# A change to a kernel

A Trainium2 kernel in Tile. Each change is traced through the code before it is run; then its result is given, and at the end why.

## The inputs

From the reference program:

~~~python
kernel_name = 'mk_adj_ffn_d2_adj_256_067d38'
~~~

The reference program's inputs, by name, type and shape:

~~~text
x: float32 [64, 256, 256]
adj: int32 [256, 256]
L0_gnn_W: float32 [256, 256]
L0_gnn_a: float32 [128]
L0_ffn_weight: float32 [256, 256]
L0_ffn_bias: float32 [256]
L1_gnn_W: float32 [256, 256]
L1_gnn_a: float32 [512, 1]
L1_ffn_router_w: float32 [8, 256]
L1_ffn_w1: float32 [8, 256, 256]
L1_ffn_b1: float32 [8, 256]
L1_ffn_w2: float32 [8, 256, 256]
L1_ffn_b2: float32 [8, 256]
~~~

## The kernel

This version passes the check below.

~~~python
from contextlib import ExitStack
import concourse.bass as bass
import concourse.tile as tile
from concourse import mybir
from concourse._compat import with_exitstack
from concourse.masks import make_identity
F32 = mybir.dt.float32
I32 = mybir.dt.int32
AF = mybir.ActivationFunctionType
ALU = mybir.AluOpType
AX = mybir.AxisListType
P = 128
SLOT_ENGINES = [mybir.EngineType.SP, mybir.EngineType.PE, mybir.EngineType.DVE]
AFTER = mybir.DependencyInfo(mybir.DependencyClass.Sync, mybir.DependencyReason.DATA)
def rows_to_all(ap: bass.AP, n: int) -> bass.AP:
    return bass.AP(tensor=ap.tensor, offset=ap.offset, ap=[[0, P], [1, n]])
@with_exitstack
def kernel_body(
    ctx: ExitStack,
    tc: tile.TileContext,
    x: bass.AP,
    adj: bass.AP,
    w0: bass.AP,
    a0: bass.AP,
    wf: bass.AP,
    bf: bass.AP,
    w1g: bass.AP,
    a1g: bass.AP,
    router: bass.AP,
    w1: bass.AP,
    b1: bass.AP,
    w2: bass.AP,
    b2: bass.AP,
    out: bass.AP,
):
    nc = tc.nc
    B, N, D = x.shape
    E = router.shape[0]
    H = 4
    HD = D // H
    KT = D // P
    NT = N // P
    EPS = 1e-5
    SLOPE0, SLOPE1 = 0.2, 0.01
    GROUPS = ((4,) * 6, (4,) * 6, (4, 4, 4), (2, 1, 1))
    HELD = 8
    assert sum(map(sum, GROUPS)) == B
    NTC = max(map(max, GROUPS)) * NT
    SLOTS = 2 * NTC + 2 * (E - 1)
    ROW = D + 2
    YPAD = 2 * 2 * E * P
    TICKS = 3
    const = ctx.enter_context(tc.tile_pool(name="const", bufs=1))
    io = ctx.enter_context(tc.tile_pool(name="io", bufs=2))
    work = ctx.enter_context(tc.tile_pool(name="work", bufs=2))
    small = ctx.enter_context(tc.tile_pool(name="small", bufs=4))
    keep = ctx.enter_context(tc.tile_pool(name="keep", bufs=1))
    psum = ctx.enter_context(tc.tile_pool(name="psum", bufs=2, space=bass.MemoryType.PSUM))
    x_rows = x.rearrange("b n d -> (b n) d")
    out_rows = out.rearrange("b n d -> (b n) d")
    def load_batch(b):
        t = io.tile([P, NT, D], F32, tag="xin", name=f"xin_{b}", bufs=6)
        nc.sync.dma_start(
            out=t, in_=x_rows[b * N : (b + 1) * N, :].rearrange("(t p) d -> p t d", p=P)
        )
        return t
    AHEAD = 3
    xin = {0: load_batch(0)}
    ident = const.tile([P, P], F32, tag="ident", name="ident")
    make_identity(nc, ident)
    ones = const.tile([P, P], F32, tag="ones", name="ones")
    nc.vector.memset(ones, 1.0)
    mean_w = const.tile([P, P], F32, tag="mean_w", name="mean_w")
    nc.vector.memset(mean_w, 1.0 / D)
    mhalf = const.tile([P, NT], F32, tag="mhalf", name="mhalf")
    nc.vector.memset(mhalf, -0.5)
    adj_i = work.tile([P, NT, N], adj.dtype, tag="z", name="adj_i", bufs=6)
    nc.scalar.dma_start(out=adj_i, in_=adj.rearrange("(t p) j -> p t j", p=P))
    masks = []
    for layer, op in enumerate((ALU.is_gt, ALU.not_equal)):
        mf = work.tile([P, NT, N], F32, tag="xT", name=f"maskf{layer}", bufs=4)
        nc.vector.tensor_scalar(mf, adj_i, 0.0, None, op0=op)
        pm = psum.tile([P, NT, N], F32, tag="tr", name="pm")
        for t in range(NT):
            for j in range(NT):
                nc.tensor.transpose(
                    pm[:, j, t * P : (t + 1) * P], mf[:, t, j * P : (j + 1) * P], ident
                )
        m = const.tile([P, NT, N], F32, tag=f"mask{layer}", name=f"mask{layer}")
        nc.vector.tensor_copy(m, pm)
        masks.append(m)
    def center(w, cols):
        pc = psum.tile([P, cols], F32, tag="mm", name="pc", bufs=3)
        for k in range(KT):
            nc.tensor.matmul(pc, mean_w, w[:, k, :], start=(k == 0), stop=(k == KT - 1))
        for k in range(KT):
            nc.vector.tensor_sub(w[:, k, :], w[:, k, :], pc)
    def gnn_weights(w, a, heads, slope, name):
        d = D // heads
        wx = const.tile([P, KT, heads, d + 3], F32, tag=name, name=name)
        for k in range(KT):
            nc.sync.dma_start(
                out=wx[:, k, :, :d],
                in_=w[k * P : (k + 1) * P, :].rearrange("p (h d) -> p h d", h=heads),
            )
        av = work.tile([P, 2, d], F32, tag="e", name=name + "_a")
        nc.scalar.dma_start(out=av.rearrange("p s d -> p (s d)"), in_=rows_to_all(a, 2 * d))
        prod = work.tile([P, heads, d], F32, tag="hp", name=name + "_p")
        for k in range(KT):
            for s, c in ((0, d + 1), (1, d)):
                nc.vector.tensor_mul(
                    prod, wx[:, k, :, :d], av[:, s : s + 1, :].to_broadcast([P, heads, d])
                )
                nc.vector.tensor_reduce(wx[:, k, :, c : c + 1], prod, AX.X, ALU.add)
            nc.vector.tensor_scalar(
                wx[:, k, :, d + 1 : d + 2], wx[:, k, :, d + 1 : d + 2], 1.0 - slope, None,
                op0=ALU.mult,
            )
            nc.vector.tensor_scalar(
                wx[:, k, :, d + 2 : d + 3], wx[:, k, :, d : d + 1], slope - 1.0, None,
                op0=ALU.mult,
            )
        flat = wx.rearrange("p k h c -> p k (h c)")
        center(flat, heads * (d + 3))
        return flat
    wx0 = gnn_weights(w0, a0, H, SLOPE0, "wx0")
    wx1 = gnn_weights(w1g, a1g, 1, SLOPE1, "wx1")
    wf_in = work.tile([P, KT, D], F32, tag="xT", name="wf_in", bufs=4)
    xin.update({b: load_batch(b) for b in range(1, AHEAD)})
    nc.scalar.dma_start(out=wf_in, in_=wf.rearrange("(t p) i -> p t i", p=P))
    wfT = const.tile([P, KT, D], F32, tag="wfT", name="wfT")
    pw = psum.tile([P, KT, D], F32, tag="tr", name="pw")
    for t in range(KT):
        for k in range(KT):
            nc.tensor.transpose(
                pw[:, k, t * P : (t + 1) * P], wf_in[:, t, k * P : (k + 1) * P], ident
            )
    nc.vector.tensor_copy(wfT, pw)
    center(wfT, D)
    bias_f = const.tile([P, D], F32, tag="bias_f", name="bias_f")
    nc.scalar.dma_start(out=bias_f, in_=rows_to_all(bf, D))
    nc.vector.tensor_scalar(bias_f, bias_f, -1.0, None, op0=ALU.add)
    r_in = work.tile([E, D], F32, tag="x1b", name="r_in")
    nc.scalar.dma_start(out=r_in, in_=router)
    rT = const.tile([P, KT, E], F32, tag="rT", name="rT")
    pr = psum.tile([P, KT, E], F32, tag="tr", name="pr")
    for k in range(KT):
        nc.tensor.transpose(pr[:, k, :], r_in[:, k * P : (k + 1) * P], ident[:E, :E])
    nc.vector.tensor_copy(rT, pr)
    C_B1, WROW = KT * D, KT * D + 64
    WBUFS = 8
    wpack = tc.dram_tile([E, P, WROW], F32, name="wpack")
    w2s = const.tile([P, E, KT * D], F32, tag="w2s", name="w2s")
    b2s = const.tile([P, E, D], F32, tag="b2s", name="b2s")
    def pack_expert(e):
        wt = io.tile([P, WROW], F32, tag="we", name=f"wt_{e}", bufs=WBUFS)
        nc.vector.memset(wt[:, C_B1:], 0.0)
        nc.sync.dma_start(
            out=wt[:, :C_B1].rearrange("p (k f) -> p k f", k=KT),
            in_=w1[e].rearrange("(k p) f -> p k f", p=P),
        )
        nc.sync.dma_start(
            out=wt[:, C_B1 : C_B1 + KT], in_=b1[e].rearrange("(t p) -> p t", p=P)
        )
        nc.sync.dma_start(
            out=w2s[:, e, :].rearrange("p (k f) -> p k f", k=KT),
            in_=w2[e].rearrange("(k p) f -> p k f", p=P),
        )
        nc.sync.dma_start(out=b2s[:, e, :], in_=rows_to_all(b2[e], D))
        nc.sync.dma_start(out=wpack[e], in_=wt)
    caps = [sum(g) * NT + 1 for g in GROUPS]
    xs_d = [
        tc.dram_tile([(E * cap + E) * P, ROW], F32, name=f"xs_{g}")
        for g, cap in enumerate(caps)
    ]
    y_d = [
        tc.dram_tile([YPAD + 2 * sum(n) * N, D], F32, name=f"y_{g}") for g, n in enumerate(GROUPS)
    ]
    base_d = [tc.dram_tile([sum(n) * N, D], F32, name=f"base_{g}") for g, n in enumerate(GROUPS)]
    held = {}
    fill = const.tile([P, E, ROW], F32, tag="fill", name="fill")
    nc.gpsimd.memset(fill, 0.0)
    nc.vector.memset(fill[:, :, D : D + 1], -1.0)
    nc.gpsimd.iota(
        fill[:, :, D + 1 : D + 2], pattern=[[2 * P, E], [1, 1]], base=0, channel_multiplier=2,
        allow_small_or_imprecise_dtypes=True,
    )
    def fill_spare():
        for xs, cap in zip(xs_d, caps):
            nc.sync.dma_start(
                out=xs[E * cap * P :, :].rearrange("(t p) c -> p t c", p=P), in_=fill
            )
        nc.vector.tensor_scalar(
            fill[:, :, D + 1 : D + 2], fill[:, :, D + 1 : D + 2], 2.0 * E * P, None, op0=ALU.add
        )
    setup = [lambda e=e: pack_expert(e) for e in range(E)] + [fill_spare]
    tri = const.tile([P, P], F32, tag="tri", name="tri")
    nc.gpsimd.memset(tri, 1.0)
    nc.gpsimd.affine_select(
        out=tri, in_=tri, pattern=[[1, P]], base=0, channel_multiplier=-1,
        compare_op=ALU.is_gt, fill=0.0,
    )
    def iota(shape, pattern, base, by_partition, name):
        t = const.tile([P] + shape, F32, tag=name, name=name)
        nc.gpsimd.iota(
            t, pattern=pattern, base=base, channel_multiplier=by_partition,
            allow_small_or_imprecise_dtypes=True,
        )
        return t
    em8 = iota([E], [[1, E]], -E, 0, "em8")
    jrow = iota([SLOTS], [[1, SLOTS]], 0, 0, "jrow")
    tok2 = iota([NTC], [[2 * P, NTC]], 0, 2, "tok2")
    part = iota([1], [[1, 1]], 0, 1, "part")
    region = []
    for g, cap in enumerate(caps):
        region.append(iota([E], [[cap, E]], 0, 0, f"region{g}"))
    scan_mask = const.tile([P, E, NTC], F32, tag="scan_mask", name="scan_mask")
    nc.vector.memset(scan_mask, 1.0)
    nc.vector.memset(scan_mask[:, :, 0:1], 0.0)
    def norm_stats(src):
        stats = small.tile([P, NT, 6], F32, tag="stats", name="stats")
        mv = small.tile([P, NT, 2], F32, tag="mv", name="mv", bufs=6)
        for t in range(NT):
            nc.vector.bn_stats(stats[:, t, :], src[:, t, :])
            nc.vector.bn_aggr(mv[:, t, :], stats[:, t, :])
        rstd = small.tile([P, NT], F32, tag="rstd", name="rstd", bufs=8)
        nc.gpsimd.tensor_scalar_add(rstd, mv[:, :, 1], EPS)
        nc.gpsimd.tensor_tensor(rstd, rstd, mhalf, ALU.pow)
        return mv, rstd
    def transposed(src):
        pt = psum.tile([P, KT, N], F32, tag="tr", name="pt")
        for t in range(NT):
            for k in range(KT):
                nc.tensor.transpose(
                    pt[:, k, t * P : (t + 1) * P], src[:, t, k * P : (k + 1) * P], ident
                )
        dst = work.tile([P, KT, N], F32, tag="xT", name="xT", bufs=4)
        nc.scalar.copy(dst, pt)
        return dst
    def projected(xT, wx, heads, rstd):
        d = D // heads
        pqs = []
        for t in range(NT):
            pq = psum.tile([P, heads, d + 3], F32, tag="mm", name="pq", bufs=3)
            for k in range(KT):
                nc.tensor.matmul(
                    pq.rearrange("p h c -> p (h c)"), xT[:, k, t * P : (t + 1) * P], wx[:, k, :],
                    start=(k == 0), stop=(k == KT - 1),
                )
            pqs.append(pq)
        q = work.tile([P, NT, heads, d + 3], F32, tag=f"q{heads}", name="q",
                       bufs=3 if heads > 1 else 2)
        for t, pq in enumerate(pqs):
            nc.scalar.activation(
                q[:, t, :, d:], pq[:, :, d:], AF.Exp, scale=rstd[:, t : t + 1]
            )
        for t, pq in enumerate(pqs):
            nc.vector.scalar_tensor_tensor(
                q[:, t, :, :d], pq[:, :, :d], rstd[:, t : t + 1],
                q[:, t, :, d : d + 1].to_broadcast([P, heads, d]), op0=ALU.mult, op1=ALU.mult,
            )
        return q
    def attention(q, heads, mask):
        d = D // heads
        probs = []
        for h0 in range(0, heads, 2):
            hs = range(h0, min(h0 + 2, heads))
            pd = psum.tile([P, len(hs), N], F32, tag="pd", name="pd", bufs=1)
            for i, h in enumerate(hs):
                for t in range(NT):
                    nc.tensor.transpose(
                        pd[:, i, t * P : (t + 1) * P],
                        q[:, t, h, d + 1 : d + 2].to_broadcast([P, P]), ident,
                    )
            for i, h in enumerate(hs):
                z = work.tile([P, NT, N], F32, tag="z", name="z", bufs=6)
                for j in range(NT):
                    nc.vector.scalar_tensor_tensor(
                        z[:, j, :], pd[:, i, :], q[:, j, h, d + 2 : d + 3], mask[:, j, :],
                        op0=ALU.max, op1=ALU.mult,
                    )
                probs.append(z)
            yield
        pvs = []
        for t in range(NT):
            pv = psum.tile([P, heads, d + 1], F32, tag="mm", name="pv", bufs=3)
            for h, z in enumerate(probs):
                for j in range(NT):
                    nc.tensor.matmul(
                        pv[:, h, :], z[:, j, t * P : (t + 1) * P], q[:, j, h, : d + 1],
                        start=(j == 0), stop=(j == NT - 1),
                    )
            pvs.append(pv)
        rinv = small.tile([P, NT, heads], F32, tag=f"rinv{heads}", name="rinv")
        for t, pv in enumerate(pvs):
            nc.vector.reciprocal(rinv[:, t, :, None], pv[:, :, d : d + 1])
        return pvs, rinv
    def batch_layers(b, g, r0, c0, xng, lg):
        x0 = xin.pop(b)
        if b + AHEAD < B:
            xin[b + AHEAD] = load_batch(b + AHEAD)
        _, rstd = norm_stats(x0)
        xT = transposed(x0)
        yield
        q = projected(xT, wx0, H, rstd)
        yield
        pvs, rinv = yield from attention(q, H, masks[0])
        hp = work.tile([P, NT, D], F32, tag="hp", name="hp")
        for t, pv in enumerate(pvs):
            nc.vector.tensor_tensor(
                hp[:, t, :].rearrange("p (h d) -> p h d", h=H), pv[:, :, :HD],
                rinv[:, t, :, None].to_broadcast([P, H, HD]), ALU.mult,
            )
        ex = work.tile([P, NT, D], F32, tag="e", name="e")
        nc.scalar.activation(ex, hp, AF.Exp)
        yield
        x1 = work.tile([P, NT, D], F32, tag="x1", name="x1", bufs=2)
        nc.vector.scalar_tensor_tensor(x1, hp, 0.0, x0, op0=ALU.max, op1=ALU.add)
        nc.vector.scalar_tensor_tensor(x1, ex, 1.0, x1, op0=ALU.min, op1=ALU.add)
        _, rstd = norm_stats(x1)
        yield
        xT = transposed(x1)
        x1b = work.tile([P, NT, D], F32, tag="x1b", name="x1b")
        nc.gpsimd.tensor_add(x1b, x1, bias_f[:, None, :].to_broadcast([P, NT, D]))
        yield
        pf = psum.tile([P, NT, D], F32, tag="mm", name="pf", bufs=3)
        for t in range(NT):
            for k in range(KT):
                nc.tensor.matmul(
                    pf[:, t, :], xT[:, k, t * P : (t + 1) * P], wfT[:, k, :],
                    start=(k == 0), stop=(k == KT - 1),
                )
        x2 = work.tile([P, NT, D], F32, tag="x2", name="x2", bufs=4)
        for t in range(NT):
            nc.vector.scalar_tensor_tensor(
                x2[:, t, :], pf[:, t, :], rstd[:, t : t + 1], x1b[:, t, :],
                op0=ALU.mult, op1=ALU.add,
            )
        yield
        _, rstd = norm_stats(x2)
        yield
        xT = transposed(x2)
        yield
        q = projected(xT, wx1, 1, rstd)
        yield
        pvs, rinv = yield from attention(q, 1, masks[1])
        rel = work.tile([P, NT, D], F32, tag="rel", name="rel")
        for t, pv in enumerate(pvs):
            nc.scalar.activation(
                rel[:, t, :], pv[:, 0, :D], AF.Relu, scale=rinv[:, t, :]
            )
        nc.gpsimd.tensor_add(x2, x2, rel)
        yield
        mv, rstd = norm_stats(x2)
        yield
        xe = keep.tile([P, NT, ROW], F32, tag="xng", name="xng", bufs=XNG)
        xn = xe[:, :, :D]
        for t in range(NT):
            nc.vector.tensor_scalar(
                xn[:, t, :], x2[:, t, :], mv[:, t, 0:1], rstd[:, t : t + 1],
                op0=ALU.subtract, op1=ALU.mult,
            )
        xng.append(xe)
        yield
        xT = transposed(xn)
        if b < B - HELD:
            nc.gpsimd.tensor_add(x2, x2, xn)
            nc.sync.dma_start(
                out=base_d[g][r0 * P : (r0 + NT) * P, :].rearrange("(t p) d -> p t d", p=P),
                in_=x2,
            )
        else:
            base = keep.tile([P, NT, D], F32, tag="base", name="base", bufs=HELD)
            nc.gpsimd.tensor_add(base, x2, xn)
            held[b] = base
        yield
        pl = psum.tile([P, NT, E], F32, tag="mm", name="pl", bufs=3)
        for t in range(NT):
            for k in range(KT):
                nc.tensor.matmul(
                    pl[:, t, :], xT[:, k, t * P : (t + 1) * P], rT[:, k, :],
                    start=(k == 0), stop=(k == KT - 1),
                )
        nc.vector.tensor_copy(lg[:, c0 : c0 + NT, :], pl)
    XNG = max(map(max, GROUPS)) + 3
    def whole(out, in_, name):
        big = 1.5 * 2.0**23
        nc.vector.tensor_scalar(out, in_, big, None, op0=ALU.add)
        nc.vector.tensor_scalar(out, out, -big, None, op0=ALU.add)
    def dispatch(g, c, nt, done, n, first, last, xng, lg, state):
        rt = lambda shape, name, bufs=1, dt=F32: keep.tile(
            [P] + shape, dt, tag=name, name=f"{name}_{g}_{c}", bufs=bufs
        )
        vec, tt = nc.vector, nc.vector.tensor_tensor
        emb = em8[:, None, :].to_broadcast([P, nt, E])
        ohs, tops, lcur = [], [], lg
        for k in range(2):
            top = rt([nt], f"top{k}")
            vec.tensor_reduce(top, lcur, AX.X, ALU.max)
            eq = rt([nt, E], "eq")
            tt(eq, lcur, top[:, :, None].to_broadcast([P, nt, E]), ALU.is_equal)
            tt(eq, eq, emb, ALU.mult)
            least = rt([nt], f"least{k}")
            vec.tensor_reduce(least, eq, AX.X, ALU.min)
            oh = rt([nt, E], f"oh{k}")
            tt(oh, emb, least[:, :, None].to_broadcast([P, nt, E]), ALU.is_equal)
            if k == 0:
                for i, xe in enumerate(xng):
                    vec.tensor_scalar(
                        xe[:, :, D : D + 1], least[:, i * NT : (i + 1) * NT, None], float(E), None,
                        op0=ALU.add,
                    )
                    vec.tensor_scalar(
                        xe[:, :, D + 1 : D + 2], tok2[:, i * NT : (i + 1) * NT, None],
                        float(YPAD + 2 * P * done), None, op0=ALU.add,
                    )
                l2 = rt([nt, E], "l2")
                vec.scalar_tensor_tensor(l2, oh, -3.0e38, lg, op0=ALU.mult, op1=ALU.add)
                lcur = l2
            ohs.append(oh)
            tops.append(top)
        m = rt([E, nt], "m")
        tt(m.rearrange("p e t -> p t e"), ohs[0], ohs[1], ALU.add)
        mf = m.rearrange("p e t -> p (e t)")
        pp = psum.tile([P, 2, E, nt], F32, tag="pd", name="pp", bufs=1)
        nc.tensor.matmul(pp[:, 0].rearrange("p e t -> p (e t)"), tri, mf, start=True, stop=True)
        nc.tensor.matmul(pp[:, 1].rearrange("p e t -> p (e t)"), ones, mf, start=True, stop=True)
        both = rt([2, E, nt], "both")
        vec.tensor_copy(both, pp)
        pre, tot = both[:, 0], both[:, 1]
        yield
        ed = rt([nt], "ed")
        tt(ed, tops[1], tops[0], ALU.subtract)
        nc.scalar.activation(ed, ed, AF.Exp)
        run = rt([E, nt], "run")
        if nt == NTC:
            vec.tensor_tensor_scan(
                run.rearrange("p e t -> p (e t)"), scan_mask.rearrange("p e t -> p (e t)"),
                both[:, 1].rearrange("p e t -> p (e t)"), 0.0, ALU.mult, ALU.add,
            )
        else:
            for e in range(E):
                vec.tensor_tensor_scan(
                    run[:, e, :], ones[:, :nt], tot[:, e, :], 0.0, ALU.mult, ALU.add
                )
        tt(pre, pre, tot, ALU.subtract)
        tt(pre, pre, run, ALU.add)
        rows, used = state
        at = rt([E], "at")
        vec.scalar_tensor_tensor(at, region[g], float(P), rows, op0=ALU.mult, op1=ALU.add)
        tt(pre, pre, at[:, :, None].to_broadcast([P, E, nt]), ALU.add)
        tt(rows[:, :, None], rows[:, :, None], run[:, :, nt - 1 : nt], ALU.add)
        wts = rt([2, nt], f"wts_{g}_{c}")
        vec.tensor_scalar(wts[:, 0], ed, 1.0, None, op0=ALU.add)
        vec.reciprocal(wts[:, 0], wts[:, 0])
        tt(wts[:, 1], ed, wts[:, 0], ALU.mult)
        posf = rt([2, nt], "posf")
        for k in range(2):
            tt(ohs[k], ohs[k], pre.rearrange("p e t -> p t e"), ALU.mult)
            vec.tensor_reduce(posf[:, k], ohs[k], AX.X, ALU.add)
        pos = rt([2, nt], "pos", 2, I32)
        vec.tensor_copy(pos, posf)
        if last:
            tt(at, at, run[:, :, nt - 1], ALU.add)
            pads = rt([E], "pads", 1, I32)
            tt(pads, at, part.to_broadcast([P, E]), ALU.add)
        else:
            pads = None
        yield
        full = rt([E], "full")
        vec.tensor_scalar(
            full, rows, 1.0 / P, (127.0 / P if last else 0.0) - 127.0 / 256.0,
            op0=ALU.mult, op1=ALU.add,
        )
        whole(full, full, "full")
        wait = rt([E], "wait")
        tt(wait, full, used, ALU.subtract)
        ends = rt([E], "ends")
        vec.tensor_tensor_scan(ends, ones[:, :E], wait, 0.0, ALU.mult, ALU.add)
        start = rt([E], "start")
        tt(start, ends, wait, ALU.subtract)
        shift = rt([E + 1], "shift")
        tt(shift[:, :E], region[g], used, ALU.add)
        tt(shift[:, :E], shift[:, :E], start, ALU.subtract)
        vec.tensor_scalar(
            shift[:, E : E + 1], ends[:, E - 1 : E], -1.0, float(E * caps[g]),
            op0=ALU.mult, op1=ALU.add,
        )
        past = rt([n, E + 1], "past")
        jb = jrow[:, :n, None].to_broadcast([P, n, E])
        tt(past[:, :, 1:], ends[:, None, :].to_broadcast([P, n, E]), jb, ALU.is_le)
        vec.memset(past[:, :, 0:1], 1.0)
        ef = rt([n], "ef", 2)
        vec.tensor_reduce(ef, past[:, :, 1:], AX.X, ALU.add)
        vec.tensor_scalar(ef, ef, float(E - 1), None, op0=ALU.min)
        mine = rt([n, E + 1], "mine")
        tt(mine[:, :, :E], past[:, :, :E], past[:, :, 1:], ALU.subtract)
        vec.tensor_copy(mine[:, :, E : E + 1], past[:, :, E : E + 1])
        tt(mine, mine, shift[:, None, :].to_broadcast([P, n, E + 1]), ALU.mult)
        tile_of = rt([n], "tile_of")
        vec.tensor_reduce(tile_of, mine, AX.X, ALU.add)
        ids = rt([2, n], "ids", 2, I32)
        vec.tensor_copy(ids[:, 0], ef)
        tt(ids[:, 1], tile_of, jrow[:, :n], ALU.add)
        took = rt([E], "took")
        vec.tensor_scalar(took, start, -1.0, float(n), op0=ALU.mult, op1=ALU.add)
        vec.scalar_tensor_tensor(took, took, 0.0, wait, op0=ALU.max, op1=ALU.min)
        tt(used, used, took, ALU.add)
        return pos, wts, ids, ef, pads
    def send(g, xe, at):
        d = nc.gpsimd.indirect_dma_start(
            out=xs_d[g][: E * caps[g] * P, :],
            out_offset=bass.IndirectOffsetOnAxis(ap=at, axis=0),
            in_=xe, in_offset=None,
        )
        tc.declare_no_dep(
            d.ins, group=f"rows{g}", reason="sent rows are all different, and none is in a full tile"
        )
        tc.add_to_no_dep_group(f"rows{g}", d.ins)
        sent[g].append(d.ins.name)
    sent = [[] for _ in GROUPS]
    returned = [[] for _ in GROUPS]
    CHUNK = 8
    FETCH = 4
    last_on = {}
    experts = {}
    def load_experts(g, ids, j, n):
        why = "counts of at most E (E - 1 at most), and a tile of the regions or a spare one"
        with ExitStack() as order:
            for ins in last_on.values():
                order.enter_context(tc.issue_after(ins))
            _, es = nc.values_load_multi_w_load_instructions(
                ids[0:1, 0, j : j + n], engines=SLOT_ENGINES, min_val=0, max_val=E - 1,
                skip_runtime_bounds_check_because=why,
            )
            _, ts = nc.values_load_multi_w_load_instructions(
                ids[0:1, 1, j : j + n], engines=SLOT_ENGINES[:1], min_val=0,
                max_val=E * caps[g] + E - 1, skip_runtime_bounds_check_because=why,
            )
        return list(zip(es, ts))
    def slot(g, j, n, ids, ef, regs, needs):
        if j % CHUNK == 0:
            regs[:] = load_experts(g, ids, j, min(CHUNK, n - j))
        e, t = regs[j % CHUNK]
        we = io.tile([P, WROW], F32, tag="we", name="we", bufs=WBUFS)
        nc.sync.dma_start(
            out=we, in_=wpack[bass.ds(e, 1), :, :].rearrange("e p c -> (e p) c")
        )
        xr = io.tile([P, ROW], F32, tag="xr", name="xr", bufs=WBUFS)
        load = nc.sync.dma_start(
            out=xr,
            in_=xs_d[g].rearrange("(t p) c -> t p c", p=P)[bass.ds(t, 1), :, :].rearrange(
                "t p c -> (t p) c"
            ),
        )
        last_on["SP"] = load.ins
        tc.add_to_no_dep_group(f"rows{g}", load.ins)
        for name in needs:
            tc.add_manual_dep(load.ins, name, AFTER, reason="any sent row may lie in the slot")
        for _ in range(FETCH):
            yield
        px = psum.tile([P, KT, P], F32, tag="tr", name="px")
        for k in range(KT):
            nc.tensor.transpose(px[:, k, :], xr[:, k * P : (k + 1) * P], ident)
        xT = work.tile([P, KT, P], F32, tag="sT", name="sT", bufs=4)
        nc.scalar.copy(xT, px)
        yield
        ph = psum.tile([P, KT, P], F32, tag="sl", name="ph")
        for f in range(KT):
            for k in range(KT):
                nc.tensor.matmul(
                    ph[:, f, :], we[:, k * D + f * P : k * D + (f + 1) * P], xT[:, k, :],
                    start=(k == 0), stop=(k == KT - 1),
                )
        hT = work.tile([P, KT, P], F32, tag="hT", name="hT", bufs=4)
        for f in range(KT):
            nc.scalar.activation(
                hT[:, f, :], ph[:, f, :], AF.Gelu, bias=we[:, C_B1 + f : C_B1 + f + 1]
            )
        yield
        py = psum.tile([P, D], F32, tag="sl", name="py")
        for f in range(KT):
            mm = nc.tensor.matmul(
                py, hT[:, f, :],
                w2s[:, bass.ds(e, 1), f * D : (f + 1) * D].rearrange("p e c -> p (e c)"),
                start=(f == 0), stop=(f == KT - 1),
            )
        last_on["PE"] = mm.ins
        y = io.tile([P, D], F32, tag="y", name="y", bufs=5)
        add = nc.vector.tensor_add(
            y, py, b2s[:, bass.ds(e, 1), :].rearrange("p e c -> p (e c)")
        )
        last_on["DVE"] = add.ins
        to = small.tile([P, 1], I32, tag="to", name="to", bufs=8)
        nc.vector.scalar_tensor_tensor(
            to, xr[:, D : D + 1], ef[:, j : j + 1], xr[:, D + 1 : D + 2],
            op0=ALU.not_equal, op1=ALU.add,
        )
        yield
        d = nc.gpsimd.indirect_dma_start(
            out=y_d[g][:, :], out_offset=bass.IndirectOffsetOnAxis(ap=to, axis=0),
            in_=y, in_offset=None,
        )
        tc.declare_no_dep(d.ins, group=f"y{g}", reason="every sent row has a row of Y of its own")
        tc.add_to_no_dep_group(f"y{g}", d.ins)
        returned[g].append(d.ins.name)
    def combine(g, row0, t, wts, i):
        b = (row0 + t * P) // N
        if b < B - HELD:
            o = io.tile([P, D], F32, tag="o", name="o", bufs=5)
            nc.sync.dma_start(out=o, in_=base_d[g][t * P : (t + 1) * P, :])
        else:
            o = held[b][:, t % NT, :]
        yk = io.tile([P, 2, D], F32, tag="yk", name="yk", bufs=4)
        load = nc.sync.dma_start(
            out=yk,
            in_=y_d[g][YPAD + 2 * t * P : YPAD + 2 * (t + 1) * P, :].rearrange(
                "(p k) d -> p k d", k=2
            ),
        )
        for name in returned[g]:
            tc.add_manual_dep(load.ins, name, AFTER, reason="any slot may hold a token's row")
        yield
        yield
        for k in range(2):
            nc.vector.scalar_tensor_tensor(
                o, yk[:, k], wts[:, k, i : i + 1], o, op0=ALU.mult, op1=ALU.add
            )
        nc.sync.dma_start(out=out_rows[row0 + t * P : row0 + (t + 1) * P, :], in_=o)
    class Rate:
        def __init__(self):
            self.jobs, self.credit, self.rate = [], 0.0, 0.0
        def add(self, jobs, steps):
            self.jobs += jobs
            self.rate = len(self.jobs) / max(steps, 1)
        def start(self):
            self.credit = min(self.credit + self.rate, 4.0)
            while self.jobs and self.credit >= 1.0:
                self.credit -= 1.0
                yield self.jobs.pop(0)
            if not self.jobs:
                self.credit = 0.0
    active = []
    slots, merges = Rate(), Rate()
    chunks = [(g, c) for g, sizes in enumerate(GROUPS) for c in range(len(sizes))]
    merge_jobs = [[] for _ in GROUPS]
    def chunk_tail(g, c, row0, done, taken, n, xng, lg, state):
        sizes = GROUPS[g]
        nt = sizes[c] * NT
        last = c + 1 == len(sizes)
        final = last and g + 1 == len(GROUPS)
        pos, wts, ids, ef, pads = yield from dispatch(
            g, c, nt, done, n, c == 0, last, xng, lg, state
        )
        yield
        for t in range(nt):
            for k in range(2):
                send(g, xng[t // NT][:, t % NT, :], pos[:, k, t : t + 1])
            if t % 3 == 2:
                yield
        if last:
            for e in range(E):
                send(g, fill[:, e, :], pads[:, e : e + 1])
            yield
        needs = list(sent[g])
        after = chunks.index((g, c)) + 1
        steps = n / 2.5 if final else 0.6 * TICKS * sizes[c]
        regs = []
        slots.add(
            [lambda j=j: slot(g, j, n, ids, ef, regs, needs) for j in range(n)], steps
        )
        merge_jobs[g] += [
            lambda t=t: combine(g, row0, done + t, wts, t) for t in range(nt)
        ]
        if last:
            while len(returned[g]) < taken + n:
                yield
            merges.add(merge_jobs[g], len(merge_jobs[g]) / (2.5 if final else 1.5))
    def run_chunks():
        b = 0
        for g, sizes in enumerate(GROUPS):
            row0 = b * N
            state = [
                keep.tile([P, E], F32, tag=f"{what}{g}", name=f"{what}{g}")
                for what in ("rows", "used")
            ]
            for t in state:
                nc.vector.memset(t, 0.0)
            done = taken = 0
            for c, nb in enumerate(sizes):
                nt = nb * NT
                upto = 2 * (done + nt) + (E - 1 if c + 1 == len(sizes) else 1 - E)
                n = upto - taken
                assert 0 < n <= SLOTS
                lg = keep.tile([P, nt, E], F32, tag="lg", name=f"lg_{g}_{c}", bufs=2)
                xng = []
                for i in range(nb):
                    def job(b=b, g=g, c=c, i=i, nb=nb, lg=lg, xng=xng, a=(row0, done, taken, n),
                            state=state):
                        yield from batch_layers(b, g, a[1] + i * NT, i * NT, xng, lg)
                        if i == nb - 1:
                            active.append(chunk_tail(g, c, *a, xng, lg, state))
                    yield job()
                    b += 1
                done += nt
                taken = upto
    batches = run_chunks()
    step = 0
    more = True
    SETUP_AT = 4
    while more or active or slots.jobs or merges.jobs:
        if step % TICKS == 0 and more:
            nxt = next(batches, None)
            more = nxt is not None
            if more:
                active.append(nxt)
        if step >= SETUP_AT and setup:
            setup.pop(0)()
        for job in slots.start():
            active.append(job())
        for job in merges.start():
            active.append(job())
        for job in list(active):
            if next(job, active) is active:
                active.remove(job)
        step += 1
_INS = [
    "x", "adj", "L0_gnn_W", "L0_gnn_a", "L0_ffn_weight", "L0_ffn_bias", "L1_gnn_W", "L1_gnn_a",
    "L1_ffn_router_w", "L1_ffn_w1", "L1_ffn_b1", "L1_ffn_w2", "L1_ffn_b2",
]
_OUTS = [((64, 256, 256), "float32")]
def kernel(**inputs):
    import numpy as _np
    import concourse.bacc as _bacc
    import concourse.tile as _tile
    from concourse import mybir as _mybir
    from concourse.bass_utils import run_bass_kernel_spmd as _run
    nc = _bacc.Bacc("TRN2", target_bir_lowering=False, num_devices=1)
    arrays, args = {}, []
    for name in _INS:
        a = _np.ascontiguousarray(inputs[name])
        arrays[f"in_{name}_dram"] = a
        args.append(
            nc.dram_tensor(
                f"in_{name}_dram", a.shape, _mybir.dt.from_np(a.dtype), kind="ExternalInput"
            ).ap()
        )
    for i, (shape, dtype) in enumerate(_OUTS):
        dt = _mybir.dt.from_np(_np.dtype(dtype))
        args.append(nc.dram_tensor(f"out_{i}_dram", shape, dt, kind="ExternalOutput").ap())
    with _tile.TileContext(nc) as tc:
        kernel_body(tc, *args)
    r = _run(nc, [arrays], core_ids=[0])
    got = tuple(r.results[0][f"out_{i}_dram"] for i in range(len(_OUTS)))
    return got[0]
~~~

## The check

Each version is built for the chip and then run in the instruction-level simulator with its race detector on. The run must end, and the outputs must be finite and agree with the reference within bounds. A version can fail by a data race, a semaphore race, a deadlock, NaN or inf, wrong values, a read of memory that it has not written, or a refusal by the build. The simulator fills memory that was never written with NaN and refuses most reads of bytes that still belong to an earlier tile. Tile gives a tile its slot at its first write; tiles of one tag take their slots in the order in which the code first writes them, while other ready work may be reordered; a deadlock over slots is found when the kernel is built.

## Change 1, to the kernel above

~~~diff
--- before.py
+++ after.py
@@ -599,7 +599,7 @@
         yield
         d = nc.gpsimd.indirect_dma_start(
             out=y_d[g][:, :], out_offset=bass.IndirectOffsetOnAxis(ap=to, axis=0),
-            in_=y, in_offset=None,
+            in_=y, in_offset=None, compute_op=ALU.add,
         )
         tc.declare_no_dep(d.ins, group=f"y{g}", reason="every sent row has a row of Y of its own")
         tc.add_to_no_dep_group(f"y{g}", d.ins)
~~~

### Trace

1. The diff has one hunk. In `slot`, the gpsimd indirect DMA that scatters `y` [128, 256] F32 into `y_d[g][:, :]` at rows `to` gains `compute_op=ALU.add`. The destination becomes a read-modify-write instead of a plain overwrite. Tags, shapes, index tile `to`, the no-dep group `y{g}` and `returned[g]` are unchanged.

2. Is the operand legal for the issuer? The Trainium skill's DMA page ties per-element accumulate to SWDGE, meaning GpSimd. The call is `nc.gpsimd.indirect_dma_start`. Source and destination are both F32, so no cast is added. DRAM is the destination and no PSUM is involved. Nothing printed gives the builder a reason to refuse, so this closes on the queue choice.

3. Could an index repeat inside one DMA or across two? The same page warns that duplicates lose addends and that an accumulate beside another access of the same bytes loses a write. `to` is `(xr[D] != ef[j]) + xr[D+1]`. For a token, `xr[D+1]` is `tok2 + YPAD + 2*P*done`, which is 2p + 256t + YPAD + 256*done, always even. In the first-choice expert's tile, `xr[D]` equals `ef`, giving the even row; in the second-choice tile it gives the next odd row. The two choices are different experts because `l2` masks the first, so token rows are all unique.

4. Pad rows carry `xr[D] = -1`, so they always add 1. Spare tiles hold 2p + 256e + 1. After `fill_spare`, `2.0 * E * P` is added, so the pads sent at the last chunk use 2EP + 2p + 256e + 1. The largest is below 4EP = `YPAD`. Spare and padding rows are therefore separate from each other and from token rows. `tile_of` walks each region tile once: `used` advances by `took`, and `shift` starts from `region + used`. Each tile is served once, so no two accumulates of a group meet at one row. The overlap hazard closes on these disjoint indices.

5. Who writes the destination before its first accumulate? `y_d = [tc.dram_tile([YPAD + 2 * sum(n) * N, D], F32, name=f"y_{g}") ...]` only allocates. A search for writers finds: `fill_spare` writes `xs_d`, `send` writes `xs_d`, `batch_layers` writes `base_d`, `pack_expert` writes `wpack`. The sole line that writes `y_d` is the changed DMA, and `combine` only reads it. No memset or zeroing DMA of `y_d` appears anywhere.

6. First trip, g = 0, j = 0: GROUPS[0] sums to 24 batches, so `y_0` has YPAD + 2*24*256 = YPAD + 12288 rows. The tile at `ids[0]` holds 128 tokens. The DMA reads the 128 target rows, adds `y` and writes back. Those rows have never been written, so they hold the simulator's NaN fill, and NaN + y = NaN. Middle trip, for instance group 1 with j = 7: `y_1` is a separate DRAM tile and is equally untouched. Last trip, group 3: `y_3` has YPAD + 4*2*256 rows, also fresh. Each group allocates its own tensor and each row is hit once, so no trip finds a finite old value.

7. Does the NaN reach the output? `combine` loads `yk` from `y_d[g][YPAD + 2*t*P : ...]`, which is the token area, after the `returned[g]` dependencies. It then computes `o = yk * wts + o` for both k and stores to `out_rows`. No select or clamp stands between them, so nothing in the kernel's own arithmetic would remove the NaN. Before the change this area was fully overwritten by the two scatters per token, which is why it needed no initialisation.

8. Are waits affected? `returned[g].append(d.ins.name)` still names the same instruction, and `AFTER` is Sync. `y` (5 bufs) and `to` (8 bufs) keep their single reader. No slot cycle or semaphore alteration follows.

9. Weighing: the uninitialised accumulate is certain on every schedule and hits the first slot of group 0. It could be labelled as a read of unwritten memory, but the fill is NaN and the DMA does arithmetic on it, so the visible sign is expected to be NaN in Y and then in the output. A refusal or race is much less likely, given steps 2 to 4. The forecast is NaN, with an unwritten-memory report as the alternative.

Verdict before the run: it produces NaN or inf (chance of passing: 3 in 100).

### Result

The version produced NaN or inf.

~~~text
NonfiniteError: y_0_189 has 65536 nan elements, 100%
~~~

## Trying a fix

Steps 5 to 7 found this fault: `y_0_189` is the unzeroed `y_0`, and 65536 equals P * 2 * D, one `yk` load in `combine`, all NaN. Every row of Y needs zeros, landed before any scatter; each scatter needs its own dependency, since its group drops order between scatters.

~~~diff
--- before.py
+++ after.py
@@ -194,5 +194,16 @@
             fill[:, :, D + 1 : D + 2], fill[:, :, D + 1 : D + 2], 2.0 * E * P, None, op0=ALU.add
         )
+    cleared = [[] for _ in GROUPS]
+    def clear_y(g):
+        total = (YPAD + 2 * sum(GROUPS[g]) * N) // P
+        for t0 in range(0, total, E):
+            t1 = min(t0 + E, total)
+            z = nc.sync.dma_start(
+                out=y_d[g][t0 * P : t1 * P, :].rearrange("(t p) d -> p t d", p=P),
+                in_=fill[:, : t1 - t0, :D],
+            )
+            cleared[g].append(z.ins.name)
     setup = [lambda e=e: pack_expert(e) for e in range(E)] + [fill_spare]
+    setup += [lambda g=g: clear_y(g) for g in range(len(GROUPS))]
     tri = const.tile([P, P], F32, tag="tri", name="tri")
     nc.gpsimd.memset(tri, 1.0)
@@ -604,4 +615,6 @@
         tc.declare_no_dep(d.ins, group=f"y{g}", reason="every sent row has a row of Y of its own")
         tc.add_to_no_dep_group(f"y{g}", d.ins)
+        for name in cleared[g]:
+            tc.add_manual_dep(d.ins, name, AFTER, reason="rows are added onto zeros")
         returned[g].append(d.ins.name)
     def combine(g, row0, t, wts, i):
~~~

The first D columns of `fill` stay zero, so the clears cover all Y rows, padding included, without another SBUF tile. Four more setup steps still precede the first scatter, which comes after four batches and `FETCH`. Each row then receives 0 + y. The manual dependencies stop a later scatter from overtaking a clear. The remaining risk is how Tile orders these extra waits or how the race detector treats accumulating scatters; a pass is likely. Chance of passing: 85 in 100.

The patched version passed the check.

The run confirms the cure (it was not run on a chip): each token row adds onto zero and the accumulate stays. It does not test the hunks singly. "Every row of Y needs zeros" is too broad: `combine` loads only from `YPAD` on. "Each row then receives 0 + y" holds for the token rows, not for all padding rows: every padding target is odd, so the even rows below `YPAD` receive no add. "Each scatter needs its own dependency" is unproven, since the clears are outside group `y{g}`. Given up: a scatter may not overlap its group's clears.

## Why change 1 failed

The rule comes from the Trainium skill's DMA page and the check's NaN fill: an accumulate reads its destination and writes it later, so every row read afterwards needs its starting value first, here zero. The unchanged kernel was protected because its scatter overwrote each token row before any read. A chip would be harmed too: it would add whatever HBM held, with right results only if that happened to be zero (not run).

The trace in hindsight. Steps 5 to 7 decided it, and they hold. Recounted: 24 batches give 2 * 24 * 256 = 12288 token rows; the largest pad row is 4EP - 1, below `YPAD`; token rows are even for the first choice and odd for the second. Step 4 misstates one detail that changes nothing: spare tiles hold 2p + 256e, and the 1 is added when `to` is computed. Step 9 left open whether unwritten memory would be reported as such; the result shows it as NaN, with a count that fits the load of `yk`, not the scatter's 32768 elements. The build accepted the accumulate, which confirms step 2. The pass of the patched version agrees with the disjoint rows of steps 3 and 4.

To carry over. When a DMA that overwrites its destination is turned into an accumulating one, look for a line that gives every target row that is read later its starting value before the first add; a buffer that was safe only because it was fully overwritten is no longer safe for that reason.
